# A change to a kernel

A Trainium2 kernel in raw Bass. Each change is traced through the code before it is run; then its result is given, and at the end why.

## The inputs

From the reference program:

~~~python
kernel_name = 'mk_gnn_preln_d2_gnn_r64_64d637'
~~~

The reference program's inputs, by name, type and shape:

~~~text
x: float32 [100000, 64]
src: int32 [50000]
dst: int32 [50000]
edge_attr_32: float32 [50000, 32]
edge_weight: float32 [50000]
L0_gnn_W_neigh: float32 [64, 64]
L0_gnn_b_neigh: float32 [64]
L0_gnn_W_self: float32 [64, 64]
L1_gnn_u: float32 [16, 1]
L1_gnn_W1: float32 [97, 128]
L1_gnn_b1: float32 [128]
L1_gnn_W2: float32 [128, 64]
L1_gnn_b2: float32 [64]
~~~

## The kernel

This version passes the check below. Parts that the changes do not touch are left out, as marked.

~~~python
import math
from contextlib import ExitStack
import concourse.bass as bass
from concourse import mybir
F32 = mybir.dt.float32
BF16 = mybir.dt.bfloat16
F16 = mybir.dt.float16
I32 = mybir.dt.int32
U32 = mybir.dt.uint32
ALU = mybir.AluOpType
ACT = mybir.ActivationFunctionType
AX = mybir.AxisListType.X
P = 128
GT = 8
DIGIT = 32
# ... lines 16 to 19 left out
        self.sem, self.paced, self.done, self.n, self.at, self.per = sem, paced, 0, 0, None, 0
    def fold(self):
        self.done += self.n
        self.at, self.n = None, 0
    def loop(self, i, per):
        self.fold()
        self.at, self.per = i, per
# ... lines 27 to 29 left out
        self.at, self.n = None, 0
    def step(self, g, per):
        assert self.at is None or self.n == self.per, (self.n, self.per)
        self.at, self.per, self.n = g, per, 0
# ... lines 34 to 47 left out
def graph_layers(nc, x, src, dst, attr, weight, w_neigh, b_neigh, w_self, u, w1, b1, w2, b2, out):
    N, D = x.shape
    E, DE = attr.shape
    HID = w1.shape[1]
    KU = 3 * DE
    FT = E // P
    TAIL = E - FT * P
    NW = -(-N // P)
    LASTN = N - (NW - 1) * P
    NG = 2 * (-(-(FT + 1) // (2 * GT)))
    NT = NG * GT
    FG = FT // GT
    RT = FT - FG * GT
    MG = FG + 1
    RE = DE + 1
# ... lines 63 to 66 left out
    WG = -(-NW // GT)
    NWP = WG * GT
# ... lines 69 to 71 left out
    CH = min(P, -(-(MEAN + 4 * math.isqrt(MEAN)) // 32) * 32)
    SL = CH
    HALF = GT // 2
    SB = max(n for n in range(GT, P + 1, GT) if NWP % n == 0)
    NB = NWP // SB
# ... lines 77 to 79 left out
    with ctx:
        def sb(name, shape, dt=F32):
            return ctx.enter_context(nc.sbuf_tensor(name, shape, dt))
        def sem(name):
            return ctx.enter_context(nc.semaphore(name))
        def dram(name, shape, dt=F32):
            return nc.dram_tensor(name, shape, dt, kind="Internal").ap()
        ROWS = E + P + 48
        by_win = dram("by_win", [SL * NWP + P * NT, RE])
        message = dram("message", [2 * ROWS, RM])
        slot_d = dram("slot_d", [NWP, SL], BF16)
        flag_d = dram("flag_d", [3, NWP, SL])
        spare = dram("spare", [16, 1])
        starts_d = dram("starts_d", [2, LANES], I32)
        ident = sb("ident", [P, P])
        identb = sb("identb", [P, P], BF16)
        identh = sb("identh", [P, P], F16)
        later = sb("later", [P, P], F16)
        before = sb("before", [P, DIGIT])
        iota_d = sb("iota_d", [P, DIGIT], BF16)
        iota_n = sb("iota_n", [P, P])
# ... lines 101 to 107 stand in the diff
        root_eps = sb("root_eps", [P, 1])
        wn2 = sb("wn2", [P, P])
        ws_raw = sb("ws_raw", [D, 2, D])
# ... lines 111 to 125 left out
        dst_i = sb("dst_i", [P, NT + GT], I32)
        ew = sb("ew", [P, NT])
# ... lines 128 to 130 left out
        next_i = sb("next_i", [P, NT], I32)
        code_i = sb("code_i", [P, NT + GT], I32)
        digit_i = sb("digit_i", [P, NT + GT], I32)
        CODES = ("win", "dst")
        code_h = {n: sb(f"code_h_{n}", [P, NT + GT], F16) for n in CODES}
        hi_b = {n: sb(f"hi_b_{n}", [P, NT + GT], BF16) for n in CODES}
        lo_b = {n: sb(f"lo_b_{n}", [P, NT + GT], BF16) for n in CODES}
        idx_win = sb("idx_win", [P, NT], U32)
        idx_msg = sb("idx_msg", [P, NT], U32)
        idx_src = sb("idx_src", [P, NT], U32)
# ... lines 141 to 150 stand in the diff
        pos_g = sb("pos_g", [P, GT])
        beyond_f = sb("beyond_f", [P, GT])
        prod = sb("prod", [P, GT, DIGIT])
        total = sb("total", [DIGIT, DIGIT])
        row_total = sb("row_total", [DIGIT, 1])
        row_base = sb("row_base", [DIGIT, 1])
        inclusive = sb("inclusive", [DIGIT, DIGIT])
        start0 = {n: sb(f"start0_{n}", [DIGIT, DIGIT]) for n in CODES}
        start_i = {n: sb(f"start_i_{n}", [DIGIT, DIGIT], I32) for n in CODES}
        falls = sb("falls", [P, 1])
        unsorted_f = sb("unsorted_f", [DIGIT, 1])
        table_off = sb("table_off", [DIGIT, 1])
        unsorted_i = sb("unsorted_i", [1, 1], I32)
        starts = sb("starts", [1, 2, LANES], I32)
        counts = sb("counts", [1, 2, NW], I32)
        longest = sb("longest", [1, 1], I32)
        RX = 8
        rows = sb("rows", [P, NT, RE])
        xg_all = sb("xg_all", [P, RX * GT * D])
        xg = [xg_all[:, b * GT * D:(b + 1) * GT * D].rearrange("p (k c) -> p k c", k=GT) for b in range(RX)]
        rest = sb("rest", [P, GT, D])
        xc = [sb(f"xc{b}", [P, GT, D]) for b in range(2)]
        sq = sb("sq", [P, GT, D])
        stat = [sb(f"stat{b}", [P, 4, GT]) for b in range(2)]
        h = [sb(f"h{b}", [P, GT, D]) for b in range(2)]
# ... lines 176 to 181 stand in the diff
        assert SL * NWP * RE == P * ZC * ZW
        zeros = sb("zeros", [P, ZW])
        arena = sb("arena", [P, 2 * SB * RE])
        kb = [arena[0:SL, b * SB * RE:(b + 1) * SB * RE].rearrange("p (w c) -> p w c", w=SB) for b in range(2)]
# ... lines 186 to 189 left out
        slots = [sb(f"slots{b}", [SB, SL], BF16) for b in range(2)]
        key_s = sb("key_s", [SB, SL])
        flags = [sb(f"flags{b}", [SB, 3, SL]) for b in range(2)]
        run_n = sb("run_n", [SB, SL])
        last_k = sb("last_k", [SB, SL])
# ... lines 195 to 197 left out
        ps = [ctx.enter_context(nc.psum_tensor(f"ps{n}", [P, 512], F32)) for n in range(8)]
        paced = {e: sem(f"paced_{e}") for e in ("sp", "pool", "act", "dve", "pe")}
# ... lines 200 to 210 left out
        h_ps = ps[6][0:DIGIT, 0:256].rearrange("p (k l) -> p k l", l=DIGIT)
        g_ps = ps[7][:, 0:256].rearrange("p (k l) -> p k l", l=DIGIT)
        e_ps = ps[7][:, 256:256 + GT]
        def ranking(name):
            return {s: sem(f"{name}_{s}") for s in (
                "oh", "done", "eq", "same", "h", "h_used", "t", "t_used", "ohT", "w", "begin", "look", "idx")}
        def digits_of(own, name, code):
            nc.vector.tensor_copy(code_h[name][:, :], code[:, :])
            own(nc.vector.tensor_scalar(digit_i[:, :], code[:, :], 5, None, ALU.arith_shift_right))
# ... lines 220 to 234 stand in the diff
            dve.sem_inc(r["oh"], 1)
            with dve.Fori(0, TRIPS) as i:
                own.loop(i, 2 * (7 if name == "dst" else 9))
                for b in range(2):
                    g = i * 2 + b
                    dve.wait_ge(r["eq"], g + 1)
                    for half in range(2):
                        last = nc.vector.tensor_tensor(
                            same[b][:, 4 * half:4 * half + 4, :], ps[2 * b + half][:, :].rearrange("p (k c) -> p k c", c=P),
                            code_h[name][:, bass.ds(g * GT + 4 * half, 4)].unsqueeze(2).to_broadcast([P, 4, P]), ALU.is_equal)
                    last.then_inc(r["same"], 1)
# ... lines 246 to 252 stand in the diff
                    own(nc.vector.tensor_copy(begin_p[b][:, 0, :, :], begin[b][:, :, :]))
                    nc.vector.tensor_tensor(begin_p[b][:, 1, :, :], begin[b][:, :, :], begin_p[b][:, 0, :, :],
                                            ALU.subtract).then_inc(r["begin"], 1)
                    dve.wait_ge(r["look"], g + 1)
# ... lines 257 to 268 left out
                    dve.sem_inc(r["idx"], 1)
                    dve.sem_inc(r["done"], 1)
                own.end(TRIPS)
        def rank_pe(pe, r):
            with pe.Fori(0, TRIPS) as i:
                for b in range(2):
# ... lines 275 to 277 left out
                    for half in range(2):
                        bank = ps[2 * b + half]
                        nc.tensor.matmul(bank[:, :].rearrange("p (k c) -> p k c", c=P), identh[:, :],
                                         later[:, :].unsqueeze(1).to_broadcast([P, 4, P]), start=True, stop=False)
                        for k in range(4):
                            last = nc.tensor.matmul(
# ... lines 284 to 288 left out
                    for k in range(GT):
                        last = nc.tensor.matmul(h_ps[:, k, :], oh_hi[b][:, k, :], oh_lo[b][:, k, :],
# ... lines 291 to 307 left out
        def rank_act(act, own, r):
            act.sem_inc(r["done"], 2)
            act.sem_inc(r["t_used"], 1)
            act.sem_inc(r["h_used"], 1)
            own.fold()
            def step(g, b, count):
                own.step(g, 2)
                act.wait_ge(r["h"], g + 1)
                act.sem_inc(paced["act"], 1)
                act.wait_ge(r["done"], g + 1)
                act.sem_inc(paced["act"], 1)
                own(nc.scalar.activation(hist[b][:, :, 1:GT + 1], h_ps.rearrange("p k l -> p l k"), ACT.Copy))
                act.sem_inc(r["w"], 1)
                act.sem_inc(r["h_used"], 1)
                act.wait_ge(r["t"], g + 1)
                act.sem_inc(paced["act"], 1)
                nc.scalar.activation(ohT[b][:, 0:4, :], ps[4][0:DIGIT, :].rearrange("p (k c) -> p k c", c=P), ACT.Copy)
                own(nc.scalar.activation(ohT[b][:, 4:8, :], ps[5][0:DIGIT, :].rearrange("p (k c) -> p k c", c=P), ACT.Copy))
                act.sem_inc(r["ohT"], 1)
                act.sem_inc(r["t_used"], 1)
            over_steps(act, NG, step)
            own.steps_end(NG)
# ... lines 330 to 360 left out
        def transpose_h(pe, bank, b, done):
            for k in range(4):
                last = nc.tensor.transpose(ps[bank][:, P * k:P * k + P],
                                           h[b][:, 2 * k:2 * k + 2, :].rearrange("p a c -> p (a c)"), ident[:, :])
            last.then_inc(done, 1)
        def split(own, part, value, left):
            own(nc.vector.tensor_copy(part[:, :, 0, :], value))
            own(nc.vector.tensor_tensor(left, value, part[:, :, 0, :], ALU.subtract))
            own(nc.vector.tensor_copy(part[:, :, 1, :], left))
            return nc.vector.tensor_tensor(part[:, :, 2, :], left, part[:, :, 1, :], ALU.subtract)
        def parts_of(row):
# ... lines 372 to 380 stand in the diff
        r_win, r_dst = ranking("rank_win"), ranking("rank_dst")
        hg = {s: sem(f"hist_{s}") for s in ("oh", "used", "rows", "base")}
        x_here = [sem(f"x_here{b}") for b in range(RX)]
        msg = {n: sem(f"msg_{n}") for n in ("h", "hT_ps", "hT", "m_ps", "row")}
        msg_out = [sem(f"msg_out{b}") for b in range(2)]
        srt = {n: sem(f"sort_{n}") for n in ("k_ps", "taken", "sorted", "end", "e_ps", "kept")}
        key_in = [sem(f"sort_in{b}") for b in range(2)]
        order_out = [sem(f"sort_out{b}") for b in range(2)]
        again_in, again_out, again_own = sem("again_in"), sem("again_out"), sem("again_own")
# ... lines 390 to 396 stand in the diff
                          source[FT * P:E].rearrange("(p o) -> p o", o=1)).then_inc(loaded[what], 16)
        k_ps = [ps[4 + 3 * b][0:SB, 0:SL] for b in range(2)]
        z_ps = ps[6][0:SL, 0:SB]
        with nc.Block() as block:
            @block.sync
# ... lines 402 to 418 stand in the diff
                    sp.dma_start(ws_raw[:, n, :], w_self).then_inc(loaded["weights"], 16)
                sp.dma_start(w1_sb[:, :], w1[0:KU, :]).then_inc(loaded["weights"], 16)
                for q in range(4):
                    sp.dma_start(w1r[DE * q:DE * q + DE, :, :],
                                 w1[0:KU, :].rearrange("(j c) o -> c j o", c=DE)).then_inc(loaded["weights"], 16)
                sp.dma_start(w1u[:, :], w1[KU, :].rearrange("(p o) -> p o", o=1)).then_inc(loaded["weights"], 16)
                sp.dma_start(b1c[:, :], b1.rearrange("(p o) -> p o", o=1)).then_inc(loaded["weights"], 16)
                sp.dma_start(u0[:, :], u[0:1, :].to_broadcast([P, 1])).then_inc(loaded["weights"], 16)
                sp.dma_start(w2_sb[:, :], w2).then_inc(loaded["weights"], 16)
                sp.dma_start(b2b[:, :], b2.unsqueeze(0).to_broadcast([P, D])).then_inc(loaded["weights"], 16)
                sp.dma_start(bnb[:, :], b_neigh.unsqueeze(0).to_broadcast([P, D])).then_inc(loaded["weights"], 16)
                for table in (message[E:ROWS, :], message[ROWS + E:2 * ROWS, :]):
                    sp.dma_start(table.rearrange("(p a) c -> p a c", a=2), fill[:, :, :]).then_inc(filled, 16)
                sp.wait_ge(made["counts"], 1)
                sp.dma_start(starts_d[1, :].rearrange("(p l) -> p l", p=DIGIT), start_i["win"][:, :]).then_inc(counts_out, 16)
                sp.wait_ge(counts_out, 16)
                for n in range(NB):
                    sp.dma_start(win_n[:, n:n + 1],
                                 starts_d[1, n * SB:n * SB + SB].rearrange("(p o) -> p o", o=1)).then_inc(loaded["counts"], 16)
                def store(g):
                    sp.wait_ge(msg["row"], g + 1)
                    if g < FG:
                        sp.dma_start(message_pt[:, g * GT:g * GT + GT, :], m_row[g % 2][:, :, :]).then_inc(msg_out[g % 2], 16)
                    else:
                        sp.dma_start(message_pt[:, FG * GT:FT, :], m_row[g % 2][:, 0:RT, :]).then_inc(msg_out[g % 2], 16)
                        sp.dma_start(message[FT * P:E, :], m_row[g % 2][0:TAIL, RT, :]).then_inc(msg_out[g % 2], 16)
                def take(n):
# ... lines 446 to 468 stand in the diff
                sp.sem_inc(made["messages"], 1)
                sp.wait_ge(loaded["weights"], 16 * 15)
                sp.wait_ge(filled, 16 * 2)
                sp.wait_ge(loaded["starts"], 16)
            @block.gpsimd
            def _(pool):
# ... lines 475 to 486 left out
                for t, full in ((ident, False), (identb, False), (identh, False), (later, True)):
                    own(nc.gpsimd.memset(t[:, :], 2048.0 if full else 0.0))
                    if full:
                        own(nc.gpsimd.affine_select(out=t[:, :], in_=t[:, :], compare_op=ALU.is_ge, fill=0.0,
                                                    base=0, pattern=[[-1, P]], channel_multiplier=1))
                    else:
                        own(nc.gpsimd.affine_select(out=t[:, :], in_=t[:, :], compare_op=ALU.not_equal, fill=1.0,
                                                    base=0, pattern=[[-1, P]], channel_multiplier=1))
                own(nc.gpsimd.memset(before[:, :], 1.0))
                own(nc.gpsimd.affine_select(out=before[:, :], in_=before[:, :], compare_op=ALU.is_gt, fill=0.0,
                                            base=0, pattern=[[1, DIGIT]], channel_multiplier=-1))
                for t, pattern, base, lane in ((iota_d, [[1, DIGIT]], 0, 0), (iota_n, [[1, P]], 0, 0),
                                               (first_of, [[P, NW + GT]], 0, 0), (row_n, [[0, 1]], 0, 1),
                                               (trash, [[1, NT]], SL * NWP, NT)):
                    own(nc.gpsimd.iota(t[:, :], pattern, base=base, channel_multiplier=lane,
# ... lines 502 to 507 stand in the diff
                pool.sem_inc(made["const"], 3)
                def gather(g):
# ... lines 510 to 534 left out
                with pool.If(pool.value_load(unsorted_i[0:1, 0:1], min_val=0, max_val=1) > 0):
# ... lines 536 to 549 left out
                    nc.gpsimd.dma_start(m_row[0][:, 0:RT, :], message_pt[:, FG * GT:FT, :]).then_inc(again_in, 16)
                    nc.gpsimd.dma_start(m_row[0][0:TAIL, RT, :], message[FT * P:E, :]).then_inc(again_in, 16)
# ... lines 552 to 555 left out
            def _(dve):
                own = own_waits(dve, "dve")
                own(nc.vector.memset(zeros[:, :], 0.0))
# ... lines 559 to 565 stand in the diff
                dve.wait_ge(made["const"], 1)
                nc.vector.tensor_scalar(code_i[:, 0:FT], src_i[:, 0:FT], P - 1, None, ALU.bitwise_and)
                own(nc.vector.tensor_scalar(code_i[0:TAIL, FT:FT + 1], src_i[0:TAIL, FT:FT + 1], P - 1, None,
                                            ALU.bitwise_and))
                own(nc.vector.tensor_scalar(rows[:, :, DE], code_i[:, 0:NT], 1.0, None, ALU.add))
# ... lines 571 to 587 stand in the diff
                own(nc.vector.tensor_scalar(hrelu[:, :], hbias[:, :], 0.0, None, ALU.max))
                own(nc.vector.tensor_copy(hrelu_b[:, :], hrelu[:, :].to_broadcast([P, P])))
                dve.sem_inc(made["hbias"], 1)
                dve.wait_ge(made["wsT_ps"], 1)
                for half in (0, D):
                    own(nc.vector.tensor_copy(wsT2[half:half + D, half:half + D], ps[0][half:half + D, 0:D]))
                dve.wait_ge(made["c0_ps"], 1)
                own(nc.vector.tensor_copy(c0b[:, :], ps[1][:, 0:D]))
# ... lines 596 to 612 stand in the diff
                    dve.wait_ge(msg["m_ps"], g + 1)
                    if g >= 2:
                        dve.wait_ge(msg_out[b], 16 * (g // 2))
                    nc.vector.tensor_copy(m_row[b][:, :, KEY], dst_f[:, g * GT:g * GT + GT])
                    split(own, parts_of(m_row[b][:, :, 0:KEY]), ps[1 + b][:, :].rearrange("p (k c) -> p k c", c=D),
                          rest[:, :, :]).then_inc(msg["row"], 1)
                def sort_batch(n):
                    b = n % 2
                    f = flags[b]
                    dve.wait_ge(srt["k_ps"], n + 1)
                    own(nc.vector.scalar_tensor_tensor(left[0][:, :], k_ps[b], float(P), iota_n[0:SB, 0:SL], ALU.mult, ALU.add))
                    dve.sem_inc(srt["taken"], 1)
                    for r in range(SL // 8):
                        eight = order[:, 8 * r:8 * r + 8]
                        own(nc.vector.max(eight, left[r % 2][:, :]))
                        if r < SL // 8 - 1:
                            own(nc.vector.match_replace(left[1 - r % 2][:, :], eight, left[r % 2][:, :], -1.0))
                    if n >= 2:
                        dve.wait_ge(order_out[b], 32 * (n // 2))
                    own(nc.vector.tensor_copy(order_i[:, :], order[:, :]))
                    own(nc.vector.tensor_scalar(place_i[:, :], order_i[:, :], P - 1, None, ALU.bitwise_and))
                    own(nc.vector.tensor_copy(slots[b][:, :], place_i[:, :]))
                    own(nc.vector.tensor_scalar(place_i[:, :], order_i[:, :], 7, None, ALU.arith_shift_right))
                    own(nc.vector.tensor_copy(key_s[:, :], place_i[:, :]))
                    own(nc.vector.tensor_tensor(f[:, 0, 1:SL], key_s[:, 1:SL], key_s[:, 0:SL - 1], ALU.is_equal))
                    own(nc.vector.tensor_scalar(f[:, 1, :], f[:, 0, :], 2.0, -1.0, ALU.mult, ALU.add))
                    own(nc.vector.tensor_scalar(f[:, 1, :], f[:, 1, :], FLT_MAX, None, ALU.mult))
                    own(nc.vector.tensor_tensor_scan(run_n[:, :], f[:, 0, :], ones[0:SB, 0:SL], 0.0, ALU.mult, ALU.add))
                    own(nc.vector.reciprocal(f[:, 2, :], run_n[:, :]))
                    dve.sem_inc(srt["sorted"], 1)
                    if n >= 1:
                        dve.wait_ge(srt["e_ps"], n)
                    own(nc.vector.tensor_tensor(last_k[:, 0:SL - 1], key_s[:, 0:SL - 1], key_s[:, 1:SL], ALU.not_equal))
                    own(nc.vector.tensor_tensor(last_k[:, 0:SL - 1], last_k[:, 0:SL - 1], key_s[:, 0:SL - 1], ALU.mult))
                    own(nc.vector.tensor_copy(last_k[:, SL - 1:SL], key_s[:, SL - 1:SL]))
                    own(nc.vector.tensor_scalar(last_k[:, :], last_k[:, :], win_ok[:, n:n + 1], -1.0, ALU.mult, ALU.add))
                    dve.sem_inc(srt["end"], 1)
# ... lines 650 to 679 stand in the diff
                    rank_dve(dve, own, r_dst, "dst", idx_msg)
                    own.fold()
                with dve.Else():
                    dve.sem_inc(own.sem, own.done - before_if)
# ... lines 684 to 707 stand in the diff
                    if g >= 2:
                        pe.wait_ge(msg["row"], g - 1)
                    for k in range(4):
                        last = nc.tensor.matmul(ps[1 + b][:, P * k:P * k + P], hT[b][:, k, :], wn2[:, :],
                                                start=True, stop=True)
                    last.then_inc(msg["m_ps"], 1)
                def keys_of(n):
                    b = n % 2
                    pe.wait_ge(key_in[b], 16 * (n // 2 + 1))
# ... lines 717 to 739 stand in the diff
                    rank_pe(pe, r_dst)
                with pe.Else():
                    pe.sem_inc(paced["pe"], 1)
            @block.scalar
            def _(act):
                own = own_waits(act, "act")
                act.wait_ge(made["zeros"], 1)
# ... lines 747 to 753 stand in the diff
                    norm_square(act, b, g + 1)
                    norm_root(act, b, g + 1)
                    act.wait_ge(msg["hT_ps"], g + 1)
                    evacuate_hT(3 * b, b, msg["hT"])
                for g in range(MG):
                    message_of(g)
                act.wait_ge(made["starts"], 4)
                own.fold()
                done = own.done
# ... lines 763 to 782 left out
        def part_of(tile, parts, *shape):
            size = math.prod(shape)
            at = taken[0]
# ... lines 786 to 1017 left out
                def store(g):
                    b = g % RING
                    act.wait_ge(w["y"], g + 1)
                    if g == WG - 1:
                        full, short = last_nodes(out)
                        act.dma_start(full, y[b][:, 0:WR, :]).then_inc(stored[b], 16)
                        act.dma_start(short, y[b][0:N % P, WR, :]).then_inc(stored[b], 16)
                    else:
                        act.dma_start(nodes_of(out, g), y[b][:, :, :]).then_inc(stored[b], 16)
# ... lines 1027 to 1129 left out
                    sp.sem_inc(paced["sp"], 1)
                    sp.dma_start(out[bass.ds(v * P, size), :], far_o[0:size, :]).then_inc(more["out"], 16)
                    sp.wait_ge(more["out"], count * 16)
                    sp.sem_inc(paced["sp"], 1)
                def tile(t, last, v, tiles, wins, d, p):
                    sp.wait_ge(over["pe"], p)
                    sp.sem_inc(paced["sp"], 1)
# ... lines 1137 to 1143 left out
                    sp.sem_inc(paced["sp"], 1)
                    sp.dma_start(out[bass.ds(v * P, size), :], far_o[0:size, :]).then_inc(over["out"], 16)
                    sp.wait_ge(over["out"], wins * 16)
                    sp.sem_inc(paced["sp"], 1)
# ... lines 1148 to 1264 left out
~~~

## The check

Each version is built for the chip and then run in the instruction-level simulator with its race detector on. The run must end, and the outputs must be finite and agree with the reference within bounds. A version can fail by a data race, a semaphore race, a deadlock, NaN or inf, wrong values, a read of memory that it has not written, or a refusal by the build. The simulator fills memory that was never written with NaN and refuses most reads of bytes that still belong to an earlier tile.

## Change 1, to the kernel above

~~~diff
--- before.py
+++ after.py
@@ -101,7 +101,8 @@
         row_n = sb("row_n", [P, 1])
         trash = sb("trash", [P, NT])
         first_of = sb("first_of", [P, NW + GT])
-        chain_mask = sb("chain_mask", [DIGIT, DIGIT, GT + 1])
+        chain_mask = sb("chain_mask", [P, DIGIT, GT + 1])
+        lane_of = sb("lane_of", [P, 2, 4])
         ones = sb("ones", [P, P])
         ones_b = sb("ones_b", [P, 2], BF16)
         eps_t = sb("eps_t", [P, 1])
@@ -141,10 +142,14 @@
         oh_hi = [sb(f"oh_hi{b}", [P, GT, DIGIT], BF16) for b in range(2)]
         oh_lo = [sb(f"oh_lo{b}", [P, GT, DIGIT], BF16) for b in range(2)]
         code_s = [sb(f"code_s{b}", [P, GT], F16) for b in range(2)]
-        ohT = [sb(f"ohT{b}", [DIGIT, GT, P], BF16) for b in range(2)]
-        hist = [sb(f"hist{b}", [DIGIT, DIGIT, GT + 1]) for b in range(2)]
-        begin = [sb(f"begin{b}", [DIGIT, DIGIT, GT + 1]) for b in range(2)]
-        begin_p = [sb(f"begin_p{b}", [DIGIT, 2, DIGIT, GT + 1], BF16) for b in range(2)]
+        ohT_all = [sb(f"ohT{b}", [P, GT, P], BF16) for b in range(2)]
+        hist_all = [sb(f"hist{b}", [P, DIGIT, GT + 1]) for b in range(2)]
+        begin_all = [sb(f"begin{b}", [P, DIGIT, GT + 1]) for b in range(2)]
+        begin_p_all = [sb(f"begin_p{b}", [P, 2, DIGIT, GT + 1], BF16) for b in range(2)]
+        ohT, hist, begin, begin_p = ([t[0:DIGIT] for t in all_] for all_ in (ohT_all, hist_all, begin_all, begin_p_all))
+        ohT4 = [t[:, 0:2, :].bitcast(F16) for t in ohT_all]
+        begin4 = [t[:, :, :, :].rearrange("p a l k -> p (a l k)")[:, 0:2 * P].bitcast(F16).rearrange("p (m c) -> p m c", m=2)
+                  for t in begin_p_all]
         same = [sb(f"same{b}", [P, GT, P], BF16) for b in range(2)]
         pos_base = sb("pos_base", [P, GT])
         pos_f = sb("pos_f", [P, GT])
@@ -176,6 +181,13 @@
         hT = [sb(f"hT{b}", [P, 4, P]) for b in range(2)]
         m_row = [sb(f"m_row{b}", [P, GT, RM]) for b in range(2)]
         idx_st = sb("idx_st", [P, GT], U32)
+        spare_oh = [t[:, :, :].rearrange("p k c -> p (k c)").bitcast(BF16).rearrange("p (n k l) -> p n k l", n=4, l=DIGIT)
+                    for t in (rest, sq)]
+        w_hi = [oh_hi[0][:, :, :], oh_hi[1][:, :, :], spare_oh[0][:, 0, :, :]]
+        w_lo = [oh_lo[0][:, :, :], oh_lo[1][:, :, :], spare_oh[0][:, 1, :, :]]
+        t_hi = [spare_oh[b][:, 2, :, :] for b in range(2)]
+        t_lo = [spare_oh[b][:, 3, :, :] for b in range(2)]
+        quad = sb("quad", [DIGIT, DIGIT, 4])
         fill = sb("fill", [ROWS - E >> 1, 2, RM])
         ZC = 12
         ZW = SL * NWP * RE // (P * ZC)
@@ -220,15 +232,140 @@
             own(nc.vector.tensor_copy(hi_b[name][:, :], digit_i[:, :]))
             own(nc.vector.tensor_scalar(digit_i[:, :], code[:, :], DIGIT - 1, None, ALU.bitwise_and))
             own(nc.vector.tensor_copy(lo_b[name][:, :], digit_i[:, :]))
-        def one_hots(g, b, name):
+        def one_hots(g, hi_to, lo_to, name):
             grid = iota_d[:, :].unsqueeze(1).to_broadcast([P, GT, DIGIT])
             hi = hi_b[name][:, bass.ds(g * GT, GT)].unsqueeze(2).to_broadcast([P, GT, DIGIT])
             lo = lo_b[name][:, bass.ds(g * GT, GT)].unsqueeze(2).to_broadcast([P, GT, DIGIT])
-            nc.vector.tensor_tensor(oh_hi[b][:, :, :], grid, hi, ALU.is_equal)
-            return nc.vector.tensor_tensor(oh_lo[b][:, :, :], grid, lo, ALU.is_equal)
+            nc.vector.tensor_tensor(hi_to, grid, hi, ALU.is_equal)
+            return nc.vector.tensor_tensor(lo_to, grid, lo, ALU.is_equal)
         def ranked_tiles(g, b, name):
             nc.vector.tensor_copy(code_s[b][:, :], code_h[name][:, bass.ds(g * GT, GT)])
-            return one_hots(g, b, name)
+            return one_hots(g, oh_hi[b][:, :, :], oh_lo[b][:, :, :], name)
+        t4_ps = ps[4][:, 0:2 * P].rearrange("p (m c) -> p m c", m=2)
+        tally_ps = ps[5][:, 0:P]
+        def place_dve(dve, own, r, hg):
+            def spread(g):
+                one_hots(g, w_hi[g % 3], w_lo[g % 3], "win").then_inc(r["oh"], 1)
+            def tallied(g):
+                if g >= 2:
+                    dve.wait_ge(hg["used"], g - 1)
+                one_hots(g, t_hi[g % 2], t_lo[g % 2], "dst").then_inc(hg["oh"], 1)
+            def same_of(g):
+                b = g % 2
+                dve.wait_ge(r["eq"], g + 1)
+                if g >= 2:
+                    dve.wait_ge(r["look"], g - 1)
+                for half in range(2):
+                    last = nc.vector.tensor_tensor(
+                        same[b][:, 4 * half:4 * half + 4, :], ps[2 * b + half][:, :].rearrange("p (k c) -> p k c", c=P),
+                        code_h["win"][:, g * GT + 4 * half:g * GT + 4 * half + 4].unsqueeze(2).to_broadcast([P, 4, P]),
+                        ALU.is_equal)
+                last.then_inc(r["same"], 1)
+            def chain(g):
+                b = g % 2
+                dve.wait_ge(r["w"], g + 1)
+                own(nc.vector.tensor_copy(hist_all[b][:, :, 0], begin_all[1 - b][:, :, GT]))
+                own(nc.vector.tensor_tensor_scan(
+                    begin_all[b][:, :, :].rearrange("p l k -> p (l k)"), chain_mask[:, :, :].rearrange("p l k -> p (l k)"),
+                    hist_all[b][:, :, :].rearrange("p l k -> p (l k)"), 0.0, ALU.mult, ALU.add))
+                if g >= 2:
+                    dve.wait_ge(r["look"], g - 1)
+                nc.vector.tensor_tensor(begin4[b][:, :, :].rearrange("p m (q l) -> p (m q) l", l=DIGIT),
+                                        begin_all[b][:, :, 0:GT].rearrange("p l k -> p k l"),
+                                        lane_of[:, :, :].rearrange("p m q -> p (m q)").unsqueeze(2).to_broadcast([P, GT, DIGIT]),
+                                        ALU.mult).then_inc(r["begin"], 1)
+            def place(g):
+                at = slice(g * GT, g * GT + GT)
+                dve.wait_ge(r["look"], g + 1)
+                own(nc.vector.tensor_tensor(prod[:, :, :], g_ps, w_lo[g % 3], ALU.mult))
+                own(nc.vector.tensor_reduce(pos_base[:, :], prod[:, :, :], AX, ALU.add))
+                own(nc.vector.tensor_tensor(pos_f[:, :], pos_base[:, :], e_ps, ALU.add))
+                nc.vector.tensor_scalar(beyond_f[:, :], pos_f[:, :], float(SL), float(1 << 23), ALU.is_ge, ALU.mult)
+                own(nc.vector.scalar_tensor_tensor(pos_g[:, :], pos_f[:, :], float(NWP), code_h["win"][:, at], ALU.mult, ALU.add))
+                own(nc.vector.tensor_tensor(pos_g[:, :], pos_g[:, :], beyond_f[:, :], ALU.add))
+                nc.vector.scalar_tensor_tensor(idx_win[:, at], pos_g[:, :], 0.0, trash[:, at], ALU.max, ALU.min).then_inc(r["idx"], 1)
+            own(nc.vector.memset(begin_all[1][:, :, GT], 0.0))
+            spread(0)
+            spread(1)
+            for g in range(MG):
+                chain(g)
+                same_of(g)
+                if g >= 1:
+                    place(g - 1)
+                if g + 2 < MG:
+                    spread(g + 2)
+                tallied(g)
+            place(MG - 1)
+            dve.wait_ge(r["idx"], MG)
+            own(nc.vector.tensor_copy(start_i["win"][:, :], begin_all[(MG - 1) % 2][0:DIGIT, :, GT]))
+        def place_pe(pe, r, hg):
+            def first(g):
+                b = g % 2
+                if g >= 2:
+                    pe.wait_ge(r["same"], g - 1)
+                for half in range(2):
+                    bank = ps[2 * b + half]
+                    nc.tensor.matmul(bank[:, :].rearrange("p (k c) -> p k c", c=P), identh[:, :],
+                                     later[:, :].unsqueeze(1).to_broadcast([P, 4, P]), start=True, stop=False)
+                    for k in range(4):
+                        t = g * GT + 4 * half + k
+                        last = nc.tensor.matmul(bank[:, P * k:P * k + P], code_h["win"][:, t:t + 1].to_broadcast([P, P]),
+                                                identh[:, :], start=False, stop=(k == 3))
+                last.then_inc(r["eq"], 1)
+                pe.wait_ge(r["oh"], g + 1)
+                if g >= 1:
+                    pe.wait_ge(r["w"], g)
+                for k in range(GT):
+                    last = nc.tensor.matmul(h_ps[:, k, :], w_hi[g % 3][:, k, :], w_lo[g % 3][:, k, :], start=True, stop=True)
+                last.then_inc(r["h"], 1)
+                if g >= 1:
+                    pe.wait_ge(r["ohT"], g)
+                for m in range(2):
+                    last = nc.tensor.matmul(t4_ps[:, m, :], w_hi[g % 3][:, 4 * m:4 * m + 4, :].rearrange("p q l -> p (q l)"),
+                                            identb[:, :], start=True, stop=True)
+                last.then_inc(r["t"], 1)
+            def second(g):
+                b = g % 2
+                pe.wait_ge(r["same"], g + 1)
+                if g >= 1:
+                    pe.wait_ge(r["idx"], g)
+                for k in range(GT):
+                    nc.tensor.matmul(e_ps[:, k:k + 1], same[b][:, k, :], ones_b[:, 0:1], start=True, stop=True)
+                pe.wait_ge(r["ohT"], g + 1)
+                pe.wait_ge(r["begin"], g + 1)
+                for m in range(2):
+                    last = nc.tensor.matmul(g_ps[:, 4 * m:4 * m + 4, :].rearrange("p q l -> p (q l)"), ohT4[b][:, m, :],
+                                            begin4[b][:, m, :], start=True, stop=True)
+                last.then_inc(r["look"], 1)
+            def tally(g):
+                pe.wait_ge(hg["oh"], g + 1)
+                for m in range(2):
+                    last = nc.tensor.matmul(tally_ps, t_hi[g % 2][:, 4 * m:4 * m + 4, :].rearrange("p q l -> p (q l)"),
+                                            t_lo[g % 2][:, 4 * m:4 * m + 4, :].rearrange("p q l -> p (q l)"),
+                                            start=(g == 0 and m == 0), stop=(g == MG - 1 and m == 1))
+                last.then_inc(hg["used"], 1)
+            first(0)
+            for g in range(MG):
+                if g + 1 < MG:
+                    first(g + 1)
+                second(g)
+                if g >= 1:
+                    tally(g - 1)
+            tally(MG - 1)
+        def place_act(act, r):
+            for g in range(MG):
+                b = g % 2
+                act.wait_ge(r["h"], g + 1)
+                if g >= 2:
+                    act.wait_ge(r["begin"], g - 1)
+                for q in range(4):
+                    last = nc.scalar.activation(hist_all[b][DIGIT * q:DIGIT * q + DIGIT, :, 1:GT + 1],
+                                                h_ps.rearrange("p k l -> p l k"), ACT.Copy)
+                last.then_inc(r["w"], 1)
+                act.wait_ge(r["t"], g + 1)
+                if g >= 2:
+                    act.wait_ge(r["look"], g - 1)
+                nc.scalar.activation(ohT4[b], t4_ps, ACT.Copy).then_inc(r["ohT"], 1)
         def rank_dve(dve, own, r, name, index):
             own(nc.vector.tensor_copy(begin[1][:, :, GT], start0[name][:, :]))
             own(ranked_tiles(0, 0, name))
@@ -246,7 +383,7 @@
                     dve.wait_ge(r["w"], g + 1)
                     own(nc.vector.tensor_copy(hist[b][:, :, 0], begin[1 - b][:, :, GT]))
                     scanned = own.note(nc.vector.tensor_tensor_scan(
-                        begin[b][:, :, :].rearrange("p l k -> p (l k)"), chain_mask[:, :, :].rearrange("p l k -> p (l k)"),
+                        begin[b][:, :, :].rearrange("p l k -> p (l k)"), chain_mask[0:DIGIT, :, :].rearrange("p l k -> p (l k)"),
                         hist[b][:, :, :].rearrange("p l k -> p (l k)"), 0.0, ALU.mult, ALU.add))
                     ranked_tiles(g + 1, 1 - b, name).then_inc(r["oh"], 1)
                     dve.wait_ge(own.sem, scanned)
@@ -372,9 +509,9 @@
             return row.bitcast(BF16).rearrange("p k (s c) -> p k s c", s=PARTS)
         def evacuate_hT(bank, b, done):
             nc.scalar.activation(hT[b][:, :, :], ps[bank][:, :].rearrange("p (k c) -> p k c", c=P), ACT.Copy).then_inc(done, 1)
-        loaded = {n: sem(f"loaded_{n}") for n in ("weights", "src", "edges", "attr", "starts", "counts", "keys")}
+        loaded = {n: sem(f"loaded_{n}") for n in ("weights", "src", "edges", "weight", "next", "attr", "starts", "counts", "keys")}
         made = {n: sem(f"made_{n}") for n in ("const", "pads", "wsT_ps", "wsT", "c0_ps", "hbias", "c0", "srcs", "rows",
-                                              "counts", "starts", "messages", "zeros")}
+                                              "counts", "starts", "messages", "zeros", "falls")}
         starts_out, counts_out = sem("starts_out"), sem("counts_out")
         filled, zeroed = sem("filled"), sem("zeroed")
         win_sent = sem("win_sent")
@@ -390,7 +527,8 @@
         message_pt = message[0:FT * P, :].rearrange("(p t) c -> p t c", p=P)
         win_rows = by_win[0:SL * NWP, :].rearrange("(s w) c -> s w c", w=NWP)
         EARLY = RX
-        assert EARLY < MG
+        SORT_AT = [EARLY + 1 + 5 * n for n in range(NB)]
+        assert EARLY < MG and SORT_AT[-1] < MG
         def edge_load(eng, tile, source, what):
             eng.dma_start(tile[:, 0:FT], source[0:FT * P].rearrange("(p t) -> p t", p=P)).then_inc(loaded[what], 16)
             eng.dma_start(tile[0:TAIL, FT:FT + 1],
@@ -402,17 +540,17 @@
             def _(sp):
                 sp.wait_ge(made["pads"], 1)
                 edge_load(sp, src_i, src, "src")
+                edge_load(sp, dst_i, dst, "edges")
                 attr_pt = attr[0:FT * P, :].rearrange("(p t) c -> p t c", p=P)
                 step_t = 4 * GT
                 for t in range(0, FT, step_t):
                     n = min(step_t, FT - t)
                     sp.dma_start(rows[:, t:t + n, 0:DE], attr_pt[:, t:t + n, :]).then_inc(loaded["attr"], 16)
                 sp.dma_start(rows[0:TAIL, FT, 0:DE], attr[FT * P:E, :]).then_inc(loaded["attr"], 16)
-                edge_load(sp, dst_i, dst, "edges")
-                edge_load(sp, ew, weight, "edges")
-                sp.dma_start(next_i[:, 0:FT], dst[1:FT * P + 1].rearrange("(p t) -> p t", p=P)).then_inc(loaded["edges"], 16)
+                edge_load(sp, ew, weight, "weight")
+                sp.dma_start(next_i[:, 0:FT], dst[1:FT * P + 1].rearrange("(p t) -> p t", p=P)).then_inc(loaded["next"], 16)
                 sp.dma_start(next_i[0:TAIL - 1, FT:FT + 1],
-                             dst[FT * P + 1:E].rearrange("(p o) -> p o", o=1)).then_inc(loaded["edges"], 16)
+                             dst[FT * P + 1:E].rearrange("(p o) -> p o", o=1)).then_inc(loaded["next"], 16)
                 sp.dma_start(wn2[0:D, 0:D], w_neigh).then_inc(loaded["weights"], 16)
                 sp.dma_start(wn2[D:P, D:P], w_neigh).then_inc(loaded["weights"], 16)
                 for n in range(2):
@@ -446,23 +584,25 @@
                     if n >= 2:
                         sp.wait_ge(srt["k_ps"], n - 1)
                     sp.dma_start(kb[n % 2][:, :, :], win_rows[:, n * SB:n * SB + SB, :]).then_inc(key_in[n % 2], 16)
-                for g in range(EARLY):
+                sp.wait_ge(made["starts"], 1)
+                sp.dma_start(starts_d[0, :].rearrange("(p l) -> p l", p=DIGIT), start_i["dst"][:, :]).then_inc(starts_out, 16)
+                sp.wait_ge(starts_out, 16)
+                sp.dma_start(starts[:, :, :], starts_d.unsqueeze(0)).then_inc(loaded["starts"], 16)
+                for g in range(SORT_AT[0] - 1):
                     store(g)
                 sp.wait_ge(win_sent, 16 * (FT + 1))
                 take(0)
                 take(1)
-                for n in range(NB):
-                    sp.wait_ge(srt["sorted"], n + 1)
-                    sp.dma_start(slot_d[n * SB:n * SB + SB, :], slots[n % 2][:, :]).then_inc(order_out[n % 2], 16)
-                    sp.dma_start(flag_d[:, n * SB:n * SB + SB, :].rearrange("f w c -> w f c"), flags[n % 2][:, :, :]).then_inc(order_out[n % 2], 16)
-                    if n + 2 < NB:
-                        take(n + 2)
-                for g in range(EARLY, MG):
-                    store(g)
-                sp.wait_ge(made["starts"], 1)
-                sp.dma_start(starts_d[0, :].rearrange("(p l) -> p l", p=DIGIT), start_i["dst"][:, :]).then_inc(starts_out, 16)
-                sp.wait_ge(starts_out, 16)
-                sp.dma_start(starts[:, :, :], starts_d.unsqueeze(0)).then_inc(loaded["starts"], 16)
+                for g in range(SORT_AT[0], MG + 2):
+                    if g >= SORT_AT[0] + 1:
+                        store(g - 2)
+                    if g in SORT_AT:
+                        n = SORT_AT.index(g)
+                        sp.wait_ge(srt["sorted"], n + 1)
+                        sp.dma_start(slot_d[n * SB:n * SB + SB, :], slots[n % 2][:, :]).then_inc(order_out[n % 2], 16)
+                        sp.dma_start(flag_d[:, n * SB:n * SB + SB, :].rearrange("f w c -> w f c"), flags[n % 2][:, :, :]).then_inc(order_out[n % 2], 16)
+                        if n + 2 < NB:
+                            take(n + 2)
                 for b in range(2):
                     sp.wait_ge(msg_out[b], 16 * (len(range(b, MG, 2)) + (b == FG % 2)))
                     sp.wait_ge(order_out[b], 32 * len(range(b, NB, 2)))
@@ -502,6 +642,11 @@
                                        allow_small_or_imprecise_dtypes=True))
                 own(nc.gpsimd.memset(chain_mask[:, :, :], 1.0))
                 own(nc.gpsimd.memset(chain_mask[:, :, 0:1], 0.0))
+                own(nc.gpsimd.memset(lane_of[:, :, :], 1.0))
+                own(nc.gpsimd.affine_select(out=lane_of[:, :, :], in_=lane_of[:, :, :], compare_op=ALU.is_ge, fill=0.0,
+                                            base=0, pattern=[[0, 2], [-DIGIT, 4]], channel_multiplier=1))
+                own(nc.gpsimd.affine_select(out=lane_of[:, :, :], in_=lane_of[:, :, :], compare_op=ALU.is_ge, fill=0.0,
+                                            base=DIGIT - 1, pattern=[[0, 2], [DIGIT, 4]], channel_multiplier=-1))
                 own(nc.gpsimd.memset(eps_t[:, :], EPS))
                 own(nc.gpsimd.memset(ones[:, :], 1.0))
                 own(nc.gpsimd.memset(ones_b[:, :], 1.0))
@@ -559,7 +704,6 @@
                 dve.sem_inc(made["zeros"], 1)
                 for b in range(2):
                     own(nc.vector.memset(flags[b][:, 0, 0:1], 0.0))
-                own(nc.vector.memset(start0["win"][:, :], 0.0))
                 dve.wait_ge(loaded["src"], 32)
                 own(nc.vector.tensor_scalar(idx_src[:, :], src_i[:, 0:NT], 0.0, None, ALU.max))
                 dve.sem_inc(made["srcs"], 1)
@@ -571,17 +715,33 @@
                 dve.sem_inc(made["rows"], 1)
                 own(nc.vector.tensor_scalar(code_i[:, :], src_i[:, :], 7, None, ALU.arith_shift_right))
                 digits_of(own, "win", code_i)
-                rank_dve(dve, own, r_win, "win", idx_win)
-                own(nc.vector.tensor_copy(start_i["win"][:, :], begin[1][:, :, GT]))
-                dve.sem_inc(made["counts"], 1)
-                dve.wait_ge(loaded["edges"], 16 * 6)
+                dve.wait_ge(loaded["edges"], 16 * 2)
                 own(nc.vector.tensor_scalar(code_i[:, :], dst_i[:, :], 7, None, ALU.arith_shift_right))
                 digits_of(own, "dst", code_i)
+                place_dve(dve, own, r_win, hg)
+                dve.sem_inc(made["counts"], 1)
+                dve.wait_ge(loaded["next"], 16 * 2)
                 own(nc.vector.tensor_scalar(next_i[:, :], next_i[:, :], 7, None, ALU.arith_shift_right))
                 own(nc.vector.tensor_tensor(near_f[:, :], next_i[:, :], code_i[:, 0:NT], ALU.is_lt))
                 own(nc.vector.tensor_reduce(falls[:, :], near_f[:, :], AX, ALU.add))
                 nc.vector.tensor_copy(src_f[:, :], src_i[:, 0:NT])
                 own(nc.vector.tensor_copy(dst_f[:, :], dst_i[:, 0:NT]))
+                dve.wait_ge(hg["used"], MG)
+                for q in range(4):
+                    own(nc.vector.tensor_copy(quad[:, :, q], ps[5][DIGIT * q:DIGIT * q + DIGIT, DIGIT * q:DIGIT * q + DIGIT]))
+                own(nc.vector.tensor_reduce(total[:, :], quad[:, :, :], AX, ALU.add))
+                own(nc.vector.tensor_reduce(row_total[:, :], total[:, :], AX, ALU.add))
+                dve.sem_inc(hg["rows"], 1)
+                dve.wait_ge(hg["base"], 1)
+                own(nc.vector.tensor_scalar(unsorted_f[:, :], ps[4][0:DIGIT, 0:1], 1.0, None, ALU.min))
+                own(nc.vector.tensor_copy(row_base[:, :], ps[6][0:DIGIT, 0:1]))
+                own(nc.vector.tensor_scalar(table_off[:, :], unsorted_f[:, :], float(ROWS), None, ALU.mult))
+                own(nc.vector.tensor_copy(unsorted_i[:, :], unsorted_f[0:1, :]))
+                own(nc.vector.tensor_tensor_scan(inclusive[:, :], ones[0:DIGIT, 0:DIGIT], total[:, :],
+                                                 row_base[:, :], ALU.mult, ALU.add))
+                own(nc.vector.tensor_tensor(start0["dst"][:, :], inclusive[:, :], total[:, :], ALU.subtract))
+                own(nc.vector.tensor_scalar(start_i["dst"][:, :], start0["dst"][:, :], table_off[:, :], None, ALU.add))
+                dve.sem_inc(made["starts"], 4)
                 dve.wait_ge(loaded["weights"], 16 * 15)
                 own(nc.vector.tensor_tensor(hbias[:, :], w1u[:, :], u0[:, :], ALU.mult))
                 own(nc.vector.tensor_tensor(hbias[:, :], hbias[:, :], b1c[:, :], ALU.add))
@@ -596,17 +756,16 @@
                 own(nc.vector.tensor_tensor(biasb[:, :], b2b[:, :], bnb[:, :], ALU.add))
                 own(nc.vector.tensor_tensor(biasb[:, :], biasb[:, :], c0b[:, :], ALU.add))
                 dve.sem_inc(made["c0"], 1)
+                dve.wait_ge(loaded["weight"], 16 * 2)
                 def message_of(g):
                     b, r = g % 2, g % RX
                     n = min(GT, FT + 1 - g * GT)
                     before_it = g // RX * 16 * GT
                     dve.wait_ge(x_here[r], before_it + 16 * n)
                     norm_centre(own, b, xg[r])
-                    dve.wait_ge(hg["used"], g + 1)
-                    one_hots(g, b, "dst").then_inc(hg["oh"], 1)
                     norm_sum(dve, b, g + 1)
-                    if g not in (0, EARLY):
-                        keep(g - 1)
+                    if g >= 2:
+                        keep(g - 2)
                     norm_scale(dve, own, b, g + 1, ew[:, g * GT:g * GT + GT]).then_inc(msg["h"], 1)
                 def keep(g):
                     b = g % 2
@@ -650,30 +809,14 @@
                     dve.wait_ge(srt["e_ps"], n + 1)
                     own(nc.vector.tensor_copy(end_n[:, n * SB:n * SB + SB], z_ps))
                     dve.sem_inc(srt["kept"], 1)
-                for g in range(EARLY):
-                    message_of(g)
-                keep(EARLY - 1)
                 dve.wait_ge(loaded["counts"], 16 * NB)
                 own(nc.vector.tensor_scalar(win_ok[:, :], win_n[:, :], float(SL), None, ALU.is_le))
-                for n in range(NB):
-                    sort_batch(n)
-                for g in range(EARLY, MG):
+                for g in range(MG):
                     message_of(g)
+                    if g in SORT_AT:
+                        sort_batch(SORT_AT.index(g))
+                keep(MG - 2)
                 keep(MG - 1)
-                dve.wait_ge(hg["used"], MG + 2)
-                own(nc.vector.tensor_copy(total[:, :], ps[5][0:DIGIT, 0:DIGIT]))
-                own(nc.vector.tensor_reduce(row_total[:, :], total[:, :], AX, ALU.add))
-                dve.sem_inc(hg["rows"], 1)
-                dve.wait_ge(hg["base"], 1)
-                own(nc.vector.tensor_scalar(unsorted_f[:, :], ps[4][0:DIGIT, 0:1], 1.0, None, ALU.min))
-                own(nc.vector.tensor_copy(row_base[:, :], ps[6][0:DIGIT, 0:1]))
-                own(nc.vector.tensor_scalar(table_off[:, :], unsorted_f[:, :], float(ROWS), None, ALU.mult))
-                own(nc.vector.tensor_copy(unsorted_i[:, :], unsorted_f[0:1, :]))
-                own(nc.vector.tensor_tensor_scan(inclusive[:, :], ones[0:DIGIT, 0:DIGIT], total[:, :],
-                                                 row_base[:, :], ALU.mult, ALU.add))
-                own(nc.vector.tensor_tensor(start0["dst"][:, :], inclusive[:, :], total[:, :], ALU.subtract))
-                own(nc.vector.tensor_scalar(start_i["dst"][:, :], start0["dst"][:, :], table_off[:, :], None, ALU.add))
-                dve.sem_inc(made["starts"], 4)
                 own.fold()
                 before_if = own.done
                 with dve.If(dve.value_load(unsorted_i[0:1, 0:1], min_val=0, max_val=1) > 0):
@@ -684,24 +827,19 @@
             @block.tensor
             def _(pe):
                 pe.wait_ge(made["const"], 1)
-                rank_pe(pe, r_win)
-                pe.wait_ge(r_win["done"], NG + 2)
-                pe.wait_ge(r_win["t_used"], NG + 1)
-                pe.wait_ge(r_win["h_used"], NG + 1)
+                place_pe(pe, r_win, hg)
+                pe.wait_ge(hg["rows"], 1)
+                nc.tensor.matmul(ps[6][0:DIGIT, 0:1], before[0:DIGIT, :], row_total[:, :], start=True, stop=True)
+                nc.tensor.matmul(ps[4][0:DIGIT, 0:1], ones[:, 0:DIGIT], falls[:, :],
+                                 start=True, stop=True).then_inc(hg["base"], 1)
                 pe.wait_ge(loaded["weights"], 16 * 15)
                 pe.wait_ge(made["hbias"], 1)
                 nc.tensor.matmul(ps[0][:, 0:D], ws_raw[:, :, :].rearrange("p a c -> p (a c)"), ident[0:D, 0:D],
                                  start=True, stop=True).then_inc(made["wsT_ps"], 1)
                 nc.tensor.matmul(ps[1][:, 0:D], hrelu_b[:, :], w2_sb[:, :], start=True, stop=True).then_inc(made["c0_ps"], 1)
                 pe.wait_ge(made["c0"], 1)
-                pe.sem_inc(hg["used"], 2)
                 def message_of(g):
                     b = g % 2
-                    pe.wait_ge(hg["oh"], g + 1)
-                    for k in range(GT):
-                        last = nc.tensor.matmul(ps[5][0:DIGIT, 0:DIGIT], oh_hi[b][:, k, :], oh_lo[b][:, k, :],
-                                                start=(g == 0 and k == 0), stop=(g == MG - 1 and k == GT - 1))
-                    last.then_inc(hg["used"], 1)
                     pe.wait_ge(msg["h"], g + 1)
                     transpose_h(pe, 3 * b, b, msg["hT_ps"])
                     pe.wait_ge(msg["hT"], g + 1)
@@ -717,23 +855,19 @@
                     if n >= 2:
                         pe.wait_ge(srt["taken"], n - 1)
                     nc.tensor.matmul(k_ps[b], kb[b][:, :, DE], ident[0:SL, 0:SL], start=True, stop=True).then_inc(srt["k_ps"], 1)
-                for g in range(EARLY):
+                for g in range(MG):
                     message_of(g)
-                keys_of(0)
-                for n in range(NB):
-                    if n + 1 < NB:
-                        keys_of(n + 1)
-                    pe.wait_ge(srt["end"], n + 1)
-                    if n >= 1:
-                        pe.wait_ge(srt["kept"], n)
-                    nc.tensor.matmul(z_ps, last_k[:, :], ident[0:SB, 0:SB], start=True, stop=True).then_inc(srt["e_ps"], 1)
-                for g in range(EARLY, MG):
-                    message_of(g)
-                pe.wait_ge(hg["rows"], 1)
+                    if g in SORT_AT:
+                        n = SORT_AT.index(g)
+                        if n == 0:
+                            keys_of(0)
+                        if n + 1 < NB:
+                            keys_of(n + 1)
+                        pe.wait_ge(srt["end"], n + 1)
+                        if n >= 1:
+                            pe.wait_ge(srt["kept"], n)
+                        nc.tensor.matmul(z_ps, last_k[:, :], ident[0:SB, 0:SB], start=True, stop=True).then_inc(srt["e_ps"], 1)
                 pe.wait_ge(srt["kept"], NB)
-                nc.tensor.matmul(ps[6][0:DIGIT, 0:1], before[0:DIGIT, :], row_total[:, :], start=True, stop=True)
-                nc.tensor.matmul(ps[4][0:DIGIT, 0:1], ones[:, 0:DIGIT], falls[:, :],
-                                 start=True, stop=True).then_inc(hg["base"], 1)
                 pe.wait_ge(made["starts"], 4)
                 pe.wait_ge(msg["row"], MG)
                 with pe.If(pe.value_load(unsorted_i[0:1, 0:1], min_val=0, max_val=1) > 0):
@@ -747,7 +881,7 @@
                 zeros_d = by_win[0:SL * NWP, :].rearrange("r c -> (r c)").rearrange("(n p f) -> n p f", p=P, f=ZW)
                 for n in range(ZC):
                     act.dma_start(zeros_d[n], zeros[:, :]).then_inc(zeroed, 16)
-                rank_act(act, own, r_win)
+                place_act(act, r_win)
                 nc.scalar.activation(root_eps[:, :], eps_t[:, :], ACT.Sqrt)
                 def message_of(g):
                     b = g % 2
~~~

### Trace

1. Hunks in order.
- `chain_mask` goes to P rows; `lane_of` [P,2,4] is new.
- `ohT`, `hist`, `begin`, `begin_p` become 32-row views of P-row tensors; `ohT4`, `begin4` are F16 views.
- `spare_oh` overlays `rest` and `sq`; `w_hi/w_lo` (3 slots), `t_hi/t_lo` (2) and `quad` are new.
- `one_hots` takes destinations. `place_dve/pe/act` are new, on banks 0-3 (equality), 4 (`t4_ps`), 5 (`tally_ps`), 6 (`h_ps`), 7 (`g_ps`, `e_ps`).
- Semaphores `weight`, `next`, `falls` are added; `SORT_AT` is added.
- SP: dst loads earlier, starts table earlier, stores interleaved with sorting.
- Pool: `lane_of` is built.
- DVE, PE: tally and starts move ahead of messages; `keep` lags by two; sorts sit inside the message loop.
- ACT: `place_act` replaces `rank_act` for win.

2. Overlay sizes. The wsT copies at `(0, D)` filling P rows give D=64. `rest` holds 8*64*4 = 2048 bytes = 1024 bf16 = 4*8*32, so the four-way view fits. `begin4` takes 256 of 576 elements of `begin_p`; `ohT4` takes 2*128 of 8*128. F16 and BF16 have equal width. SBUF growth is 32 + 512 bytes; row counts do not cost more, since the allocator reserves all partitions.

3. Is the four-lane lookup right? `t4_ps[:, m, :]` = w_hi(4 tiles).T @ ident: row 32q+hi, column p. `begin4[p,m,q,l] = begin[p,l,4m+q] * lane_of[p,m,q]`. The selects keep p-32q >= 0 and 31-p+32q >= 0, hence only p in quadrant q. The product is begin[hi,l,4m+q] for each edge; multiplied by `w_lo` and reduced, it gives one count. Rows 32q..32q+31 of `hist_all` are filled by four ACT copies from rows 0-31, column 0 by DVE, so no NaN meets the zero mask. F16 is exact to 2048, and larger counts stay above SL, where `beyond_f` sends them to trash. Values agree.

4. Initial trips. `begin_all[1][:, :, GT]` is memset and owned before `chain(0)`. `chain_mask` column 0 is zero, so begin[:,l,0] is the carry. `lane_of` is written by Pool before `made["const"]`, which DVE and PE wait for. All first reads have writers.

5. Three-slot reuse: `spread(g+2)` writes slot (g-1)%3. For g=1 it writes slot 0. PE's `first(0)` reads slot 0 for h and t; `chain(1)` waited `r["w"] >= 2`, which ACT raised after `r["h"] >= 2`, a matmul behind the t matmuls of step 0. TensorE matmuls complete in program order by the Trainium skill's TensorE page. DVE's own read in `place(0)` is owned earlier. Ordered.

6. Two-slot buffers.
- `hist_all[0]` at g=2: ACT waits `begin >= 1`, raised after the owned scan of chain(0).
- `ohT4[0]` at g=2: waits `look >= 1`, the last matmul of second(0).
- `begin4[0]` and `same[0]` at g=2: DVE waits `look >= 1`.
- `t_hi[0]` at g=2: `hg["used"] >= 1`, from tally(0).
Each wait names the last reader.

7. PSUM. The Trainium skill's PSUM page makes any two engines on one bank and quadrant an error.
- Banks 0/1 at g=2: PE waits `same >= 1`.
- Bank 6: `w >= g`, on the last of four ACT reads.
- Bank 4: `ohT >= g`.
- Bank 7: `idx >= g`, after `place(g-1)` has read both `g_ps` and `e_ps`.
- Bank 5: DVE reads only after `used >= MG`.
In bank 7 each matmul is a one-shot start, so clearing bits loses nothing. In bank 5 only g=0, m=0 starts, the rest accumulate across the full 128 columns. Off-diagonal blocks are ignored by the `quad` copies, and the four diagonal ones sum to the histogram. No collision.

8. Can the three engines block? PE: first(0); then per g first(g+1), second(g), tally(g-1). DVE: spread 0,1; per g chain, same, place(g-1), spread(g+2), tallied(g). For g=1: first(1) wants oh 2 (given), w 1, ohT 1; second(0) wants same 1, begin 1 (trip 0). chain(1) wants w 2, from first(1). place(0) wants look 1. tallied(0) is issued in trip 0, so tally(0) proceeds. Middle g: first(g+1) wants oh g+2, spread in trip g-1; same >= g, from trip g-1. Last: no spread, place(MG-1) wants look MG, then tally(MG-1) wants oh MG, given in trip MG-1. No cycle.

9. After ranking: DVE waits `used` MG, writes `row_total`, raises `rows`; PE then writes banks 6 and 4. ACT's readings of them were ended through w (seen by DVE) and ohT MG (seen by PE). PE reaches banks 0 and 1 after `rows`, past all DVE equality reads. DVE's reads of banks 4 and 6 precede `hbias`, which PE waits before going on. `falls` is owned before `rows`. `code_i` still holds dst>>7 for `near_f`.

10. Load counts: `edges` 2, `weight` 2, `next` 2 DMAs, waited at 32 each, before `dst_i`, `ew`, `next_i` are read. DVE needs `loaded["counts"]`, which SP supplies before it waits `made["starts"]`; DVE raises `made["counts"]` and `made["starts"]` earlier than it needs anything from the later SP part.

11. Messages with lag two. At g=2 DVE does keep(0), needing m_ps 1, before h(2). PE message 2 wants `row >= 1`: given. h[0] rewritten at g=2 follows m_ps 1, behind the transposes. `rest` and `sq` are touched here only after `used` MG; ACT's square follows DVE's centring. The end runs keep(MG-2), keep(MG-1), so row reaches MG.

12. Sorting at g=9, 14, and so on. SP stores 0-7 first, needing row 8: keep(7) in message 9, before sort_batch(0). PE then runs keys 0 and 1, then waits `end` 1. keep(8) wants msg_out[0] >= 64: stores 0,2,4,6. keep(10), at message 12, wants store(8), done by SP at g=10. At 14 SP stores 12 (row 13, keep(12) in message 14), then waits sorted 2. keys_of(2) needs take(2), issued after sorted 1. SP ends at g=MG+1 with store(MG-1). The schedule closes.

13. Unseen: Pool's scatter and gather waits (510-534). `idx` now rises MG times rather than NG, and `r_win["done"]` no longer rises; a hidden wait for `idx` beyond MG, or on `r_win["done"]`, would hang. The printed lines show no such wait remaining.

14. Weighing: no printed line leads to a fault. The riskiest new access is the reuse of `w_hi` slot (g-1)%3 by `spread(g+2)`, closed by `dve.wait_ge(r["w"], g + 1)` in `chain`. Residual risk is a hidden Pool count or a view form refused by the builder. The forecast is a pass.

Verdict before the run: it passes the check (chance of passing: 77 in 100).

### Result

The version read memory that it had not written, or went out of bounds.

~~~text
RuntimeError: Attempt to read data for sbuf tensor code_h_win (id: 47) accessed memory that's uninitialized
~~~

## Trying a fix

The message names the SBUF tensor `code_h_win`; 47 is its id. DVE alone writes it, in `digits_of(own, "win", code_i)`, after the source indices have landed. In `place_pe`, `first(0)` skips its only earlier wait, on `r["same"]`, since g is 0. PE has waited only for `made["const"]`, which Pool raises, so the equality matmuls read `code_h["win"][:, t:t + 1]` unordered against that copy. The change's `pe.wait_ge(r["oh"], g + 1)` stands behind them, too late; step 4 overlooked this reader. A repair must order the first equality read after the digits. `spread(0)` raises `r["oh"]` after `digits_of` on the same engine, so moving the existing wait ahead of the equality matmuls suffices without another semaphore. `same_of` and `place` read the tensor on DVE, and the tally reads have `hg["oh"]`.

~~~diff
--- before.py
+++ after.py
@@ -302,4 +302,5 @@
             def first(g):
                 b = g % 2
+                pe.wait_ge(r["oh"], g + 1)
                 if g >= 2:
                     pe.wait_ge(r["same"], g - 1)
@@ -313,5 +314,4 @@
                                                 identh[:, :], start=False, stop=(k == 3))
                 last.then_inc(r["eq"], 1)
-                pe.wait_ge(r["oh"], g + 1)
                 if g >= 1:
                     pe.wait_ge(r["w"], g)
~~~

The first `oh` count follows the copy into `code_h_win`, so PE can no longer read it early. The moved wait closes no cycle: `spread(0)` and `spread(1)` precede every trip, and `spread(g + 2)` precedes `same_of(g + 2)`, which needs that group's `eq`. No count or memory total changes. The early stop may still hide a Pool wait in left-out lines, a partition-offset copy or a race in the overlays; the printed orders make a pass more likely than not. Chance of passing: 77 in 100.

The patched version passed the check.

The pass confirms that TensorE's unordered first read of `code_h["win"]` was the fault; the patched version was not run on a chip. The patch cures it with somewhat more order than needed: the equality matmuls of `first(0)` now also wait for the `dst` digits and the one-hots of `spread(0)`, and later groups for their own `spread(g)`. That overlap is given up, and the rest of the change stays.

## Why change 1 failed

The engines run independently and are ordered only through semaphores, as the Trainium skill's architecture page states. A count protects a read only if the wait for it stands ahead of the read. Before the change, `rank_dve` raised `r["oh"]` after the owned `ranked_tiles(0, 0, name)`; likely a wait for it stood in the left-out lines of `rank_pe`, ahead of its equality matmuls. A chip could be harmed too, since the equality matrix could be built from stale SBUF bytes and edges could get wrong positions.

The trace in hindsight. Step 4 is wrong. It closed with "All first reads have writers", having checked `made["const"]` for the constants that Pool builds, and never asked when TensorE may first read a product of VectorE. Step 8 traced what `first(1)` waits for but listed no need for `first(0)`, so the missing order stayed unseen. Step 14's "no printed line leads to a fault" is therefore false as well: the printed lines of `first(g)` show the read ahead of the wait.

Step 10's counts hold, but they cover VectorE's reads and say nothing of when TensorE may read what VectorE makes of the loads. The patched version leaves the hand-offs of steps 5 to 7 as they were.

To carry over. When a loop is rewritten for another engine order, list for its first trip each operand that another engine writes, and name the wait ahead of its read that proves the write has finished. A wait on another product proves nothing about this one unless its count comes only after this one's write has finished, as that of `made["const"]` does not here, and a wait placed a few instructions later protects nothing above it.
